# A change to a kernel

A Trainium2 kernel in raw Bass. Each change is traced through the code before it is run; then its result is given, and at the end why.

## The inputs

From the reference program:

~~~python
kernel_name = 'mk_adaln_ffn_d1_seqx_r2_e0f863'
~~~

The reference program's inputs, by name, type and shape:

~~~text
x: float32 [16, 512, 512]
itok_B_0_2: int32 [16]
L0_cond_W1: float32 [512, 128]
L0_cond_b1: float32 [128]
L0_cond_v: float32 [128]
L0_ffn_ln_gamma: float32 [512]
L0_ffn_ln_beta: float32 [512]
L0_ffn_fc1_q: int32 [512, 2048]
L0_ffn_fc1_scales: float32 [4, 2048]
L0_ffn_fc1_bias: float32 [2048]
L0_ffn_fc2_q: int32 [2048, 512]
L0_ffn_fc2_scales: float32 [16, 512]
L0_ffn_fc2_bias: float32 [512]
~~~

## The kernel

This version passes the check below. Parts that the changes do not touch are left out, as marked.

~~~python
from contextlib import ExitStack
import concourse.bass as bass
from concourse import mybir
ALU = mybir.AluOpType
ACT = mybir.ActivationFunctionType
AX_X = mybir.AxisListType.X
F32 = mybir.dt.float32
F32R = mybir.dt.float32r
I32 = mybir.dt.int32
P = 128
NEG = -1e30
EPS = 1e-5
def build(nc, x, itok, cond_w, cond_b, cond_v, gamma, beta, fc1_q, fc1_s, fc1_b, fc2_q, fc2_s, fc2_b, out):
    B, S, D = x.shape
    F = fc1_q.shape[1]
# ... lines 16 to 34 stand in the diff
        w2_lo = sb("w2_lo", [P, NF, D], F32R)
        wc_hi = sb("wc_hi", [P, ND, P], F32R)
        wc_lo = sb("wc_lo", [P, ND, P], F32R)
        hT_hi = sb("hT_hi", [P, ND, S], F32R)
        hT_lo = sb("hT_lo", [P, ND, S], F32R)
        xt = [sb(f"x{p}", [P, NJ, D]) for p in range(2)]
        scratch = sb("scratch", [P, NJ * SLOT])
        xs_hi = sb("xs_hi", [P, D], F32R)
        xs_lo = sb("xs_lo", [P, D], F32R)
        part_hi = sb("part_hi", [P, S], F32R)
        part_lo = sb("part_lo", [P, S], F32R)
        coef_hi = sb("coef_hi", [P, S], F32R)
# ... lines 47 to 65 stand in the diff
        bet = sb("bet", [P, ND])
        b1 = sb("b1", [P, NF])
        b1x = sb("b1x", [P, NF])
        tok_i = sb("tok_i", [P, B], I32)
        tok = sb("tok", [P, B])
        is0 = sb("is0", [P, B])
        is1 = sb("is1", [P, B])
        row_i = sb("row_i", [P, NJ], I32)
        row_f = sb("row_f", [P, NJ])
        row_a = sb("row_a", [P, NJ])
        row_b = sb("row_b", [P, NJ])
        par = sb("par", [P, B, 8])
        cur = sb("cur", [P, 8])
# ... lines 79 to 91 left out
        dcnt = small()
# ... lines 93 to 99 left out
        rstd = [small() for _ in range(2)]
        th = scratch[:, 0:S]
# ... lines 102 to 106 left out
        pooled = [scratch[:, J * SLOT:J * SLOT + D] for J in range(NJ)]
        wc_f = scratch[:, SLOT:SLOT + ND * P]
        def by_block(ap):
            return ap.rearrange("p (j n) -> p j n", j=NJ)
        def f32(ap):
            return ap.bitcast(F32)
        def bank(name):
            return ctx.enter_context(nc.psum_tensor(name, [P, 512], F32))
        z_ps = [bank(f"z_ps{r}") for r in range(NJ)]
        y_ps = [bank(f"y_ps{i}") for i in range(2)]
# ... lines 117 to 133 stand in the diff
        b1_ready = sem("b1_ready")
        xt_tr = sem("xt_tr")
        xt_hi = sem("xt_hi")
        xt_ready = sem("xt_ready")
        at_done = sem("at_done")
        tanh_done = sem("tanh_done")
        sc_mm = sem("sc_mm")
        sc_ready = sem("sc_ready")
        args_ready = sem("args_ready")
        exp_done = sem("exp_done")
# ... lines 144 to 146 left out
        xs_used = sem("xs_used")
        usum_done = sem("usum_done")
        usum_ready = sem("usum_ready")
# ... lines 150 to 165 left out
        fc2_done = sem("fc2_done")
        final_done = sem("final_done")
        LAST = 2 * NF - 4
        PE_PLAN = {3: [("T", 0)], 4: [("AT", 0), ("T", 1)], 5: [("AT", 1), ("T", 2)], 6: [("AT", 2), ("T", 3)],
                   7: [("AT", 3)], 8: [("SC", 0)], 13: [("U", 0)], 14: [("U", 1), ("USUM", 0)], 15: [("U", 2)],
                   16: [("U", 3), ("DSUM", 0)], 17: [("PZ", 0)], 18: [("PZ", 1)], 19: [("PZ", 2)], 20: [("PZ", 3)]}
        ACT_PLAN = {3: [("XT", 0)], 4: [("XT", 1)], 5: [("XT", 2)], 6: [("XT", 3)], 7: [("TANH", 0)],
                    8: [("SC", 0)], 12: [("EXP", 0)], 16: [("U", 0)], 17: [("PZ", 0)], 18: [("PZ", 1)],
                    19: [("PZ", 2)], 20: [("PZ", 3)]}
        DVE_PLAN = {3: [("XT", 0)], 4: [("XT", 1)], 5: [("XT", 2)], 6: [("XT", 3)], 7: [("PAR", 0)],
# ... lines 176 to 184 stand in the diff
            x_dram = x.rearrange("b (j p) d -> (b j) p d", p=P)
# ... lines 186 to 192 stand in the diff
            load_x(0, 0)
            sp.dma_start(wc_f.rearrange("p (c a) -> p c a", c=ND), cond_w.rearrange("(c p) a -> p c a", p=P)).then_inc(const_in, 16)
            sp.dma_start(b1c[:], cond_b.rearrange("(p o) -> p o", o=1)).then_inc(const_in, 16)
            sp.dma_start(v_col[:], cond_v.rearrange("(p o) -> p o", o=1)).then_inc(const_in, 16)
# ... lines 197 to 231 stand in the diff
            for b in (B - 2, B - 1):
                for J in range(NJ):
                    store(b, b % 2, J)
            for J in range(NJ):
                sp.wait_ge(stored[J], 16 * B)
        @block.gpsimd
        def _(pool):
            done = [0]
            def link(ins):
                done[0] += 1
                ins.then_inc(pool_const, 1)
                pool.wait_ge(pool_const, done[0])
            link(nc.gpsimd.memset(ident[:], 0.0))
            link(nc.gpsimd.affine_select(out=ident[:], in_=ident[:], compare_op=ALU.not_equal, fill=1.0, base=0,
                                         pattern=[[-1, P]], channel_multiplier=1))
            link(nc.gpsimd.memset(sgn[:], 0.0))
            link(nc.gpsimd.affine_select(out=sgn[:], in_=sgn[:], compare_op=ALU.is_ge, fill=1.0, base=0,
                                         pattern=[[-1, P]], channel_multiplier=1))
            link(nc.gpsimd.affine_select(out=sgn[:], in_=sgn[:], compare_op=ALU.is_ge, fill=-1.0, base=0,
                                         pattern=[[1, P]], channel_multiplier=-1))
            link(nc.gpsimd.memset(sgn_blk[:], 0.0))
            link(nc.gpsimd.memset(pen_sel[:], 0.0))
            link(nc.gpsimd.memset(pen_own[:], 0.0))
            for q in range(4):
                rows = slice(32 * q, 32 * q + 32)
                link(nc.gpsimd.affine_select(out=sgn_blk[rows, :], in_=sgn_blk[rows, :], compare_op=ALU.is_ge,
                                             fill=1.0, base=0, pattern=[[-1, NJ]], channel_multiplier=1))
                link(nc.gpsimd.affine_select(out=sgn_blk[rows, :], in_=sgn_blk[rows, :], compare_op=ALU.is_ge,
                                             fill=-1.0, base=0, pattern=[[1, NJ]], channel_multiplier=-1))
                link(nc.gpsimd.affine_select(out=pen_sel[rows, :], in_=pen_sel[rows, :], compare_op=ALU.is_equal,
                                             fill=NEG, base=0, pattern=[[1, NJ]], channel_multiplier=-1))
                link(nc.gpsimd.affine_select(out=pen_own[rows, :], in_=pen_own[rows, :], compare_op=ALU.not_equal,
                                             fill=NEG, base=0, pattern=[[1, NJ]], channel_multiplier=-1))
            link(nc.gpsimd.iota(row_i[:], pattern=[[P, NJ]], base=0, channel_multiplier=1))
            link(nc.gpsimd.memset(one_col, 1.0))
            assert done[0] == POOL_CONSTS
# ... lines 268 to 275 stand in the diff
                nc.gpsimd.tensor_tensor(xs_lo[:], xt[p][:, J, :], f32(xs_hi[:]), ALU.subtract).then_inc(xs_ready, 1)
            def add_bias(a, p, J):
                pool.wait_ge(res_added, a * NJ + (J + 1))
                nc.gpsimd.tensor_tensor(xt[p][:, J, :], xt[p][:, J, :], b2h[:], ALU.add).then_inc(bias_added, 1)
            def stage_a(a, p, first=False):
                for n in range(8):
                    split_x(a, p, n)
                if first:
                    pool.wait_ge(bias_in, 16)
                    link(nc.gpsimd.tensor_scalar(b2h[:], b2h[:], 0.5, None, ALU.mult))
# ... lines 286 to 288 left out
            with pool.Fori(0, B // 2 - 1) as i:
                stage_a(i * 2 + 1, 1)
                stage_a(i * 2 + 2, 0)
            stage_a(B - 1, 1)
        @block.scalar
        def _(act):
            def copy(o, i):
                return nc.scalar.activation(o, i, ACT.Copy)
            def xt_hi_part(a, s):
                act.wait_ge(xt_tr, a * NJ + (s + 1))
                if s:
                    act.wait_ge(at_done, a * NJ + s)
                copy(part_hi[:], a_ps[0][:]).then_inc(xt_hi, 1)
            def tanh(a, _):
                act.wait_ge(at_done, a * NJ + NJ)
                nc.scalar.activation(th, a_ps[1][:], ACT.Tanh, bias=b1c[:, 0:1]).then_inc(tanh_done, 1)
            def scores(a, _):
                act.wait_ge(sc_mm, a + 1)
                copy(sc_row, a_ps[0][:]).then_inc(sc_ready, 1)
            def exps(a, _):
# ... lines 309 to 314 left out
            def u_hi_part(a, _):
                act.wait_ge(xs_used, a * 8 + NJ)
                copy(u_rows[:], a_ps[0][:]).then_inc(u_hi, 1)
            def pool_rows(a, J):
# ... lines 319 to 321 left out
                nc.scalar.activation(pooled[J], a_ps[J % 2][:], ACT.Copy, scale=c_row[:, J:J + 1]).then_inc(pooled_done, 1)
            def h_hi_part(a, c):
                if c == 0 and not (isinstance(a, int) and a == 0):
                    act.wait_ge(fc1_done, a * NF)
                act.wait_ge(h_tr, a * ND + (c + 1))
                copy(hT_hi[:, c, :], a_ps[c % 2][:]).then_inc(hT_hi_done, 1)
            steps = {"XT": xt_hi_part, "TANH": tanh, "SC": scores, "EXP": exps, "U": u_hi_part, "PZ": pool_rows}
            def silu(b, k):
                act.wait_ge(fc1_done, b * NF + (k + 1))
# ... lines 331 to 336 stand in the diff
                        silu(b, k)
                    else:
                        act.wait_ge(fc1_done, b * NF + (k + 1))
                        act.wait_ge(split_done, b * NF + (k - 1))
                        nc.scalar.activation(y_f[k % 2][:], y_ps[k % 2][:], ACT.Silu,
                                             bias=b1[:, k:k + 1]).then_inc(silu_done, 1)
# ... lines 343 to 370 stand in the diff
            with act.Fori(1, B // 2 - 1) as i:
                ffn(i * 2, True)
                ffn(i * 2 + 1, True)
            ffn(B - 2, True)
            ffn(B - 1, False)
        @block.vector
        def _(dve):
            v = nc.vector
            done = [0]
            def link(ins):
                done[0] += 1
# ... lines 382 to 388 stand in the diff
            link(v.tensor_copy(wc_flat[0], wc_f))
            link(v.tensor_tensor(wc_flat[1], wc_f, f32(wc_flat[0]), ALU.subtract))
            link(v.tensor_copy(tok[:], tok_i[:]))
            link(v.tensor_scalar(is0[:], tok[:], 0.0, None, ALU.is_equal))
            link(v.tensor_scalar(is1[:], tok[:], 1.0, None, ALU.is_equal))
            link(v.tensor_tensor(par[:, :, 0], is1[:], is0[:], ALU.subtract))
            link(v.tensor_scalar(par[:, :, 1], tok[:], 0.0, NEG, ALU.not_equal, ALU.mult))
            link(v.tensor_scalar(par[:, :, 2], tok[:], 1.0, NEG, ALU.not_equal, ALU.mult))
            link(v.tensor_scalar(par[:, :, 3], par[:, :, 0], 0.0, NEG, ALU.not_equal, ALU.mult))
            dve.wait_ge(pool_const, POOL_CONSTS)
            link(v.tensor_copy(row_f[:], row_i[:]))
            link(v.tensor_scalar(row_a[:], row_f[:], float(S - 2), None, ALU.subtract))
            link(v.tensor_scalar(row_b[:], row_f[:], -1.0, 1.0, ALU.mult, ALU.add))
            for J in range(NJ):
                cnt = par[:, :, 4 + J]
                link(v.tensor_scalar(cnt, is0[:], row_a[:, J:J + 1], float(S - 1), ALU.mult, ALU.add))
                link(v.scalar_tensor_tensor(cnt, is1[:], row_b[:, J:J + 1], cnt, ALU.mult, ALU.add))
            v.tensor_copy(b1[:], b1x[:]).then_inc(consts_ready, 1)
            class Chain:
                def __init__(self, a):
                    self.base, self.n = a * A_STEPS, 0
# ... lines 410 to 413 left out
            def xt_lo_part(a, s, p, ch):
                dve.wait_ge(xt_hi, a * NJ + (s + 1))
                v.tensor_tensor(part_lo[:], a_ps[0][:], f32(part_hi[:]), ALU.subtract).then_inc(xt_ready, 1)
            def params(a, _, p, ch):
                flat = par[:].rearrange("p b k -> p (b k)")
                ch(v.tensor_copy(cur[:], flat[:, bass.ds(a * 8, 8)]))
                ch(v.tensor_scalar(pen_p[:], sgn[:], cur[:, 0:1], NEG, ALU.is_equal, ALU.mult))
                ch(v.tensor_scalar(pen_c[:], sgn_blk[:], cur[:, 0:1], NEG, ALU.is_equal, ALU.mult))
                ch(v.tensor_tensor(pen_c[:], pen_c[:], pen_own[:], ALU.min))
            def scans(a, _, p, ch):
# ... lines 424 to 428 left out
            def columns(a, _, p, ch):
                ch(v.tensor_reduce(blk_max[:], by_block(sc_row), AX_X, ALU.max))
                ch(v.tensor_tensor(by_block(th), by_block(sc_row), ident[:].rearrange("p (o n) -> p o n", o=1).to_broadcast([P, NJ, P]), ALU.mult))
                ch(v.tensor_reduce(s_col[:], by_block(th), AX_X, ALU.add))
                ch(v.tensor_tensor(e_arg[:], s_col[:], blk_max[:], ALU.subtract))
                ch(v.tensor_tensor(m_sel[:], blk_max[:], pen_sel[:], ALU.add))
                ch(v.tensor_reduce(m_col[:], m_sel[:], AX_X, ALU.max))
            def row_max(a, _, p, ch):
                ch(v.tensor_tensor(th, fwd[:, 0:S], bwd[:, 1:S + 1], ALU.max))
                ch(v.tensor_scalar(sc_row, fwd[:, 1:S + 1], cur[:, 1:2], None, ALU.add))
                ch(v.scalar_tensor_tensor(sc_row, bwd[:, 0:S], cur[:, 2:3], sc_row, ALU.add, ALU.max))
                ch(v.scalar_tensor_tensor(sc_row, th, cur[:, 3:4], sc_row, ALU.add, ALU.max))
            def exp_args(a, _, p, ch):
                ch(v.tensor_tensor(by_block(p_f), pen_p[:].rearrange("p (o n) -> p o n", o=1).to_broadcast([P, NJ, P]), by_block(sc_row), ALU.subtract))
                v.tensor_tensor(by_block(c_f), pen_c[:].rearrange("p (n o) -> p n o", o=1).to_broadcast([P, NJ, P]), by_block(sc_row),
                                ALU.subtract).then_inc(args_ready, 1)
            def split_e(a, _, p, ch):
                dve.wait_ge(exp_done, a * 6 + 1)
                flat = e_cols[:].rearrange("p l m -> p (l m)")
                def diag(q):
                    return flat[:, 32 * q:32 * q + (NJ - 1) * (P + 1) + 1:P + 1]
                ch(v.tensor_copy(diag(0), e_f[:]))
                ch(v.tensor_copy(diag(2), e_f[:]))
                ch(v.tensor_tensor(diag(1), e_f[:], f32(diag(0)), ALU.subtract))
                v.tensor_tensor(diag(3), e_f[:], f32(diag(0)), ALU.subtract).then_inc(e_ready, 1)
            def split_pc(a, _, p, ch):
                dve.wait_ge(exp_done, a * 6 + 6)
                ch(v.tensor_copy(part_hi[:], p_f))
                ch(v.tensor_tensor(part_lo[:], p_f, f32(part_hi[:]), ALU.subtract))
                ch(v.tensor_copy(coef_hi[:], c_f))
# ... lines 459 to 469 stand in the diff
                v.tensor_tensor(u_rows[64:, :], a_ps[0][64:, :], f32(u_rows[64:, :]), ALU.subtract).then_inc(u_ready, 1)
            def row_stats(a, J, p, ch):
                dve.wait_ge(pooled_done, a * NJ + (J + 1))
                ch(v.bn_stats(stats[:, J, :], pooled[J]))
                dve.wait_ge(xs_ready, a * 8 + (NJ + J + 1))
                v.tensor_tensor(xt[p][:, J, :], xt[p][:, J, :], pooled[J], ALU.add).then_inc(res_added, 1)
                ch(v.bn_aggr(mv[:, J, :], stats[:, J, :]))
            def row_rstd(a, _, p, ch):
                ch(v.tensor_scalar(ve[:], mv[:, :, 1], EPS, None, ALU.add))
                ch(v.tensor_scalar(rs_i[:].bitcast(I32), ve[:].bitcast(I32), 1, None, ALU.logical_shift_right))
                ch(v.tensor_scalar(rstd[0][:].bitcast(I32), rs_i[:].bitcast(I32), -1.0, float(0x5f3759df), ALU.mult, ALU.add))
                for n in range(3):
                    y, new = rstd[n % 2], rstd[(n + 1) % 2]
                    ch(v.tensor_tensor(nt[:], y[:], y[:], ALU.mult))
                    ch(v.scalar_tensor_tensor(nt[:], nt[:], -0.5, ve[:], ALU.mult, ALU.mult))
                    ch(v.scalar_tensor_tensor(new[:], nt[:], 1.5, y[:], ALU.add, ALU.mult))
            def normalise(a, _, p, ch):
                dve.wait_ge(res_added, a * NJ + NJ)
                for J in range(NJ):
                    v.tensor_scalar(pooled[J], pooled[J], mv[:, J, 0:1], rstd[1][:, J:J + 1], ALU.subtract,
                                    ALU.mult).then_inc(h_ready, 1)
            def h_lo_part(a, c):
                dve.wait_ge(hT_hi_done, a * ND + (c + 1))
                v.tensor_tensor(hT_lo[:, c, :], a_ps[c % 2][:], f32(hT_hi[:, c, :]), ALU.subtract).then_inc(hT_done, 1)
            steps = {"XT": xt_lo_part, "PAR": params, "SCAN": scans, "COLS": columns, "ROWMAX": row_max,
                     "ARGS": exp_args, "E": split_e, "PC": split_pc, "USUM": split_usum, "DSUM": row_scale,
                     "U": split_u, "LN": row_stats, "RSTD": row_rstd, "H": normalise}
            def split_y(b, k):
                dve.wait_ge(silu_done, b * NF + (k + 1))
                if k >= 2 or not (isinstance(b, int) and b == 0):
                    dve.wait_ge(fc2_done, b * NF + (k - 1))
                v.tensor_copy(y_hi[k % 2][:], y_f[k % 2][:]).then_inc(yhi_done, 1)
                dve.wait_ge(yhi_done, b * NF + (k + 1))
                v.tensor_tensor(y_lo[k % 2][:], y_f[k % 2][:], f32(y_hi[k % 2][:]), ALU.subtract).then_inc(split_done, 1)
            def finish(b, p):
                dve.wait_ge(fc2_done, b * NF + NF)
# ... lines 506 to 517 stand in the diff
                if with_a:
                    assert ch.n == A_STEPS, ch.n
# ... lines 520 to 552 stand in the diff
                ffn(i * 2 + 1, 1, True)
            ffn(B - 2, 0, True)
            ffn(B - 1, 1, False)
        @block.tensor
# ... lines 557 to 581 stand in the diff
            def u_sum(a, L, p):
                if L == 0:
                    pe.wait_ge(e_ready, a + 1)
                pe.wait_ge(xs_ready, a * 8 + (L + 1))
                mm(a_ps[0][:], e_cols[:, L, :], xs_hi[:], start=(L == 0), stop=False)
# ... lines 587 to 603 stand in the diff
                if J == 0:
                    pe.wait_ge(u_ready, a + 1)
                elif J == 1:
                    pe.wait_ge(c_ready, a + 1)
                else:
                    pe.wait_ge(pooled_done, a * NJ + (J - 1))
                pe.wait_ge(xs_ready, a * 8 + (NJ + J + 1))
                mm(o, part_hi[:, cols], xs_hi[:], start=True, stop=False)
                mm(o, part_hi[:, cols], xs_lo[:], start=False, stop=False)
                mm(o, part_lo[:, cols], xs_hi[:], start=False, stop=False).then_inc(xs_used, 1)
                mm(o, coef_hi[:, cols], u_rows[:], start=False, stop=False)
                mm(o, coef_lo[:, cols], u_rows[:], start=False, stop=True).then_inc(pz_done, 1)
            def transpose_h(a, c):
                if c == 0:
                    pe.wait_ge(h_ready, a * NJ + NJ)
                if c >= 2:
                    pe.wait_ge(hT_done, a * ND + (c - 1))
                for J in range(NJ):
                    last = nc.tensor.transpose(a_ps[c % 2][:, J * P:(J + 1) * P], pooled[J][:, c * P:(c + 1) * P], ident[:])
                last.then_inc(h_tr, 1)
            steps = {"T": transpose_x, "AT": project, "SC": scores, "U": u_sum, "USUM": e_sums, "DSUM": p_sums,
                     "PZ": pool_block}
            def fc1(b, k):
                if k < 2:
                    pe.wait_ge(hT_done, b * ND + ND)
                if k >= 2 or not (isinstance(b, int) and b == 0):
                    pe.wait_ge(silu_done, b * NF + (k - 1))
                o, cols = y_ps[k % 2][:], slice(k * P, (k + 1) * P)
                for c in range(ND):
                    mm(o, w1_hi[:, c, cols], hT_hi[:, c, :], start=(c == 0), stop=False)
                    mm(o, w1_hi[:, c, cols], hT_lo[:, c, :], start=False, stop=False)
# ... lines 635 to 642 stand in the diff
                    mm(z_ps[r][:], y_hi[k % 2][:, rows], w2_hi[:, k, :], start=(k == 0), stop=False)
                    mm(z_ps[r][:], y_hi[k % 2][:, rows], w2_lo[:, k, :], start=False, stop=False)
                    last = mm(z_ps[r][:], y_lo[k % 2][:, rows], w2_hi[:, k, :], start=False, stop=(k == NF - 1))
                last.then_inc(fc2_done, 1)
            def ffn(b, p, with_a):
                for h in range(LAST):
                    if h % 2 == 0:
                        fc1(b, h // 2 + 2)
                    else:
                        fc2(b, h // 2)
                    if with_a:
                        for name, n in PE_PLAN.get(h, []):
                            steps[name](b + 1, n, 1 - p)
                if with_a:
                    transpose_h(b + 1, 0)
                    transpose_h(b + 1, 1)
                fc2(b, NF - 2)
                if with_a:
                    transpose_h(b + 1, 2)
                    transpose_h(b + 1, 3)
                fc2(b, NF - 1)
                if with_a:
                    fc1(b + 1, 0)
# ... lines 666 to 683 stand in the diff
            ffn(0, 0, True)
            ffn(1, 1, True)
            with pe.Fori(1, B // 2 - 1) as i:
                ffn(i * 2, 0, True)
                ffn(i * 2 + 1, 1, True)
            ffn(B - 2, 0, True)
            ffn(B - 1, 1, False)
_INS = ['x', 'itok_B_0_2', 'L0_cond_W1', 'L0_cond_b1', 'L0_cond_v', 'L0_ffn_ln_gamma', 'L0_ffn_ln_beta',
        'L0_ffn_fc1_q', 'L0_ffn_fc1_scales', 'L0_ffn_fc1_bias', 'L0_ffn_fc2_q', 'L0_ffn_fc2_scales',
        'L0_ffn_fc2_bias']
def kernel(**inputs):
# ... lines 695 to 700 left out
    for name in _INS:
        a = _np.ascontiguousarray(inputs[name])
        arrays[f"in_{name}_dram"] = a
        args.append(nc.dram_tensor(f"in_{name}_dram", a.shape, _mybir.dt.from_np(a.dtype), kind="ExternalInput").ap())
    shape = arrays["in_x_dram"].shape
    args.append(nc.dram_tensor("out_0_dram", shape, _mybir.dt.float32, kind="ExternalOutput").ap())
# ... lines 707 to 709 left out
~~~

## The check

Each version is built for the chip and then run in the instruction-level simulator with its race detector on. The run must end, and the outputs must be finite and agree with the reference within bounds. A version can fail by a data race, a semaphore race, a deadlock, NaN or inf, wrong values, a read of memory that it has not written, or a refusal by the build. The simulator fills memory that was never written with NaN and refuses most reads of bytes that still belong to an earlier tile.

## Change 1, to the kernel above

~~~diff
--- before.py
+++ after.py
@@ -16,19 +16,21 @@
     NJ = S // P
     ND = D // P
     NF = F // P
-    UNIT = 512
-    NQ = F // UNIT
+    NG = NF // ND
     assert cond_w.shape == [D, P] or tuple(cond_w.shape) == (D, P)
     assert S == 512 and D == 512 and NJ == 4 and ND == 4 and NF == 16 and B % 2 == 0
-    NPREP = ND * NQ + NF
     SLOT = 514
     POOL_CONSTS = 26
-    A_STEPS = 47
+    A_STEPS = 49
     with ExitStack() as ctx:
         def sb(name, shape, dt=F32):
             return ctx.enter_context(nc.sbuf_tensor(name, shape, dt))
         def sem(name):
             return ctx.enter_context(nc.semaphore(name))
+        with ExitStack() as raw:
+            q1, s1, q2, s2 = (raw.enter_context(nc.sbuf_tensor(name, shape, dt)) for name, shape, dt in (
+                ("fc1_codes", [P, ND, F], I32), ("fc1_scaled", [P, ND, F], F32),
+                ("fc2_codes", [P, NF, D], I32), ("fc2_scaled", [P, NF, D], F32)))
         w1_hi = sb("w1_hi", [P, ND, F], F32R)
         w1_lo = sb("w1_lo", [P, ND, F], F32R)
         w2_hi = sb("w2_hi", [P, NF, D], F32R)
@@ -47,19 +49,18 @@
         coef_lo = sb("coef_lo", [P, S], F32R)
         e_cols = sb("e_cols", [P, NJ, P], F32R)
         u_rows = sb("u_rows", [P, D], F32R)
-        u_sums = sb("u_sums", [P, 2], F32R)
+        u_sums = sb("u_sums", [P, P], F32R)
         y_f = [sb(f"y_f{i}", [P, S]) for i in range(2)]
         y_hi = [sb(f"y_hi{i}", [P, S], F32R) for i in range(2)]
         y_lo = [sb(f"y_lo{i}", [P, S], F32R) for i in range(2)]
         b2h = sb("b2h", [P, D])
-        stage_s = [y_f[0], y_f[1], b2h, sb("stage_s3", [P, UNIT])]
         ident = sb("ident", [P, P])
         v_bc = sb("v_bc", [P, P])
         sgn = sb("sgn", [P, P])
         sgn_blk = sb("sgn_blk", [P, NJ])
         pen_sel = sb("pen_sel", [P, NJ])
         pen_own = sb("pen_own", [P, NJ])
-        ones2 = sb("ones2", [P, 2], F32R)
+        ones = sb("ones", [P, P], F32R)
         b1c = sb("b1c", [P, 1])
         v_col = sb("v_col", [P, 1])
         gam = sb("gam", [P, ND])
@@ -117,17 +118,15 @@
         a_ps = [bank(f"a_ps{i}") for i in range(2)]
         const_in = sem("const_in")
         bias_in = sem("bias_in")
-        x_in = [sem(f"x_in{J}") for J in range(NJ)]
+        x_in = [[sem(f"x_in{p}_{J}") for J in range(NJ)] for p in range(2)]
         stored = [sem(f"stored{J}") for J in range(NJ)]
         pool_const = sem("pool_const")
         pool_step = sem("pool_step")
         dve_const = sem("dve_const")
         dve_step = sem("dve_step")
         consts_ready = sem("consts_ready")
-        q_in = [sem(f"q_in{j}") for j in range(4)]
-        s_in = [sem(f"s_in{j}") for j in range(4)]
+        w_in = [sem(f"w_in{g}") for g in range(2 * ND)]
         wf_ready = sem("wf_ready")
-        wg_ready = sem("wg_ready")
         whi_ready = sem("whi_ready")
         w_ready = sem("w_ready")
         beta_done = sem("beta_done")
@@ -176,9 +175,20 @@
                     8: [("SCAN", 0)], 9: [("COLS", 0)], 10: [("ROWMAX", 0)], 11: [("ARGS", 0)], 12: [("E", 0)],
                     13: [("PC", 0)], 14: [("USUM", 0)], 16: [("DSUM", 0), ("U", 0)], 17: [("LN", 0)],
                     18: [("LN", 1)], 19: [("LN", 2)], 20: [("LN", 3)], 21: [("RSTD", 0)], 22: [("H", 0)]}
-        def in_order(plan):
-            return [step for h in sorted(plan) for step in plan[h]]
-        stage_q = [xt[1][:, j, :] for j in range(4)]
+        def in_order(plan, units=()):
+            out = list(dict(units).get("first", []))
+            for h in sorted(plan):
+                for step in plan[h]:
+                    out += [step] + list(dict(units).get(step, []))
+            return out
+        DVE_UNITS = {("XT", 3): [("D", 0)], ("ARGS", 0): [("D", 1), ("D", 2)], ("PC", 0): [("L", 0), ("D", 3)],
+                     ("DSUM", 0): [("L", 1)], ("U", 0): [("L", 2)], ("LN", 0): [("D", 4)], ("LN", 1): [("L", 3)],
+                     ("LN", 2): [("D", 5)]}
+        ACT_UNITS = {("SC", 0): [("H", 0)], ("EXP", 0): [("H", 1), ("H", 2)], ("U", 0): [("H", 3)],
+                     ("PZ", 2): [("H", 4)], ("PZ", 3): [("H", 5)]}
+        DVE_LATE = {0: [("L", 5)], 1: [("D", 6)], 2: [("D", 7)], 4: [("L", 6)], 5: [("L", 7)]}
+        ACT_LATE = {2: [("H", 6)], 3: [("H", 7)]}
+        PE_UNITS = {("SC", 0): [("B", 0), ("B", 1), ("B", 2)], ("U", 3): [("B", 3)]}
         block = ctx.enter_context(nc.Block())
         @block.sync
         def _(sp):
@@ -186,7 +196,7 @@
             out_dram = out.rearrange("b (j p) d -> (b j) p d", p=P)
             def load_x(a, p):
                 for J in range(NJ):
-                    sp.dma_start(xt[p][:, J, :], x_dram[bass.ds(a * NJ + J, 1), :, :].rearrange("a p d -> p (a d)")).then_inc(x_in[J], 16)
+                    sp.dma_start(xt[p][:, J, :], x_dram[bass.ds(a * NJ + J, 1), :, :].rearrange("a p d -> p (a d)")).then_inc(x_in[p][J], 16)
             def store(b, p, J):
                 sp.wait_ge(final_done, b * NJ + (J + 1))
                 sp.dma_start(out_dram[bass.ds(b * NJ + J, 1), :, :].rearrange("a p d -> p (a d)"), xt[p][:, J, :]).then_inc(stored[J], 16)
@@ -197,35 +207,22 @@
             sp.dma_start(gam[:], gamma.rearrange("(c p) -> p c", p=P), allow_slow_non_contiguous=True).then_inc(const_in, 16)
             sp.dma_start(bet[:], beta.rearrange("(c p) -> p c", p=P), allow_slow_non_contiguous=True).then_inc(const_in, 16)
             sp.dma_start(b1x[:], fc1_b.rearrange("(c p) -> p c", p=P), allow_slow_non_contiguous=True).then_inc(const_in, 16)
+            sp.dma_start(b2h[:], fc2_b.rearrange("(o d) -> o d", o=1).to_broadcast([P, D])).then_inc(bias_in, 16)
             sp.dma_start(tok_i[:], itok.rearrange("(o d) -> o d", o=1).to_broadcast([P, B])).then_inc(const_in, 16)
-            def load_unit(i, j, q_src, s_src, wait):
-                if wait is not None:
-                    sp.wait_ge(w_ready, i * 4 + (j - 3))
-                    sp.wait_ge(beta_done, wait)
-                sp.dma_start(stage_q[j].bitcast(I32), q_src).then_inc(q_in[j], 16)
-                sp.dma_start(stage_s[j][:], s_src.to_broadcast([P, UNIT])).then_inc(s_in[j], 16)
-            def load_w1(i, wait):
-                for j in range(NQ):
-                    load_unit(i, j, fc1_q[bass.ds(i * P, P), j * UNIT:(j + 1) * UNIT],
-                              fc1_s[bass.ds(i, 1), j * UNIT:(j + 1) * UNIT], i * 4 + (j - 3) if wait else None)
-            def load_w2(i):
-                for j in range(4):
-                    load_unit(i + ND, j, fc2_q[bass.ds((i * 4 + j) * P, P), :],
-                              fc2_s[bass.ds(i * 4 + j, 1), :], ND * NQ)
-            load_w1(0, False)
-            with sp.Fori(1, ND) as i:
-                load_w1(i, True)
-            with sp.Fori(0, NF // 4) as i:
-                load_w2(i)
-            sp.wait_ge(w_ready, NPREP)
-            sp.dma_start(b2h[:], fc2_b.rearrange("(o d) -> o d", o=1).to_broadcast([P, D])).then_inc(bias_in, 16)
+            for c in range(ND):
+                sp.dma_start(q1[:, c, :], fc1_q[c * P:(c + 1) * P, :]).then_inc(w_in[c], 16)
+                sp.dma_start(s1[:, c, :], fc1_s[c:c + 1, :].to_broadcast([P, F])).then_inc(w_in[c], 16)
+            for g in range(ND):
+                rows = slice(g * NG, (g + 1) * NG)
+                sp.dma_start(q2[:, rows, :], fc2_q[g * NG * P:(g + 1) * NG * P, :].rearrange("(k p) d -> p k d", p=P)).then_inc(w_in[ND + g], 16)
+                sp.dma_start(s2[:, rows, :], fc2_s[rows, :].rearrange("(o k) d -> o k d", o=1).to_broadcast([P, NG, D])).then_inc(w_in[ND + g], 16)
             load_x(1, 1)
             def turn(b, p):
                 for J in range(NJ):
                     store(b - 1, p, J)
                 for J in range(NJ):
                     sp.wait_ge(stored[J], b * 16)
-                    sp.dma_start(xt[p][:, J, :], x_dram[bass.ds((b + 1) * NJ + J, 1), :, :].rearrange("a p d -> p (a d)")).then_inc(x_in[J], 16)
+                    sp.dma_start(xt[p][:, J, :], x_dram[bass.ds((b + 1) * NJ + J, 1), :, :].rearrange("a p d -> p (a d)")).then_inc(x_in[p][J], 16)
             with sp.Fori(0, B // 2 - 1) as i:
                 turn(i * 2 + 1, 0)
                 turn(i * 2 + 2, 1)
@@ -268,8 +265,9 @@
             def split_x(a, p, n):
                 J = n % NJ
                 if n < NJ:
-                    pool.wait_ge(x_in[J], a * 16 + 16)
-                pool.wait_ge(xs_used, a * 8 + n)
+                    pool.wait_ge(x_in[p][J], a * 8 + (16 - 8 * p))
+                if n or not isinstance(a, int) or a:
+                    pool.wait_ge(xs_used, a * 8 + n)
                 nc.gpsimd.tensor_tensor(xs_hi[:], xt[p][:, J, :], one_col[:, 0:1].to_broadcast([P, D]),
                                         ALU.mult).then_inc(pool_step, 1)
                 pool.wait_ge(pool_step, a * 8 + (n + 1))
@@ -331,6 +329,13 @@
                 if k >= 2 or not (isinstance(b, int) and b == 0):
                     act.wait_ge(split_done, b * NF + (k - 1))
                 nc.scalar.activation(y_f[k % 2][:], y_ps[k % 2][:], ACT.Silu, bias=b1[:, k:k + 1]).then_inc(silu_done, 1)
+            def w_hi_part(g, _):
+                act.wait_ge(wf_ready, g + 1)
+                if g < ND:
+                    nc.scalar.activation(w1_hi[:, g, :], s1[:, g, :], ACT.Copy, scale=gam[:, g:g + 1]).then_inc(whi_ready, 1)
+                else:
+                    rows = slice((g - ND) * NG, (g - ND + 1) * NG)
+                    nc.scalar.activation(w2_hi[:, rows, :], s2[:, rows, :], ACT.Copy, scale=0.5).then_inc(whi_ready, 1)
             def ffn(b, with_a, first=False):
                 for k in range(2):
                     if first:
@@ -343,28 +348,23 @@
                 for h in range(LAST):
                     if h % 2 == 0:
                         silu(b, h // 2 + 2)
+                    if first:
+                        for _, g in ACT_LATE.get(h, []):
+                            w_hi_part(g, 0)
                     if with_a:
                         for name, n in ACT_PLAN.get(h, []):
                             steps[name](b + 1, n)
                 if with_a:
                     for c in range(ND):
                         h_hi_part(b + 1, c)
-            def split_w(i, j, dst):
-                act.wait_ge(wg_ready, i * 4 + (j + 1))
-                copy(dst, stage_s[j][:]).then_inc(whi_ready, 1)
-            w1_flat = w1_hi[:].rearrange("p c f -> p (c f)")
-            w2_flat = w2_hi[:].rearrange("p c f -> p (c f)")
             act.wait_ge(consts_ready, 1)
-            for name, n in in_order(ACT_PLAN):
-                steps[name](0, n)
+            for name, n in in_order(ACT_PLAN, ACT_UNITS):
+                if name == "H":
+                    w_hi_part(n, 0)
+                else:
+                    steps[name](0, n)
             for c in range(ND):
                 h_hi_part(0, c)
-            with act.Fori(0, ND) as i:
-                for j in range(NQ):
-                    split_w(i, j, w1_flat[:, bass.ds(i * F + j * UNIT, UNIT)])
-            with act.Fori(0, NF // 4) as i:
-                for j in range(4):
-                    split_w(i + ND, j, w2_flat[:, bass.ds((i * 4 + j) * D, D)])
             act.wait_ge(b1_ready, 1)
             ffn(0, True, True)
             ffn(1, True)
@@ -382,7 +382,7 @@
                 ins.then_inc(dve_const, 1)
                 dve.wait_ge(dve_const, done[0])
             link(v.memset(f32(e_cols[:]), 0.0))
-            link(v.memset(f32(ones2[:]), 1.0))
+            link(v.memset(f32(ones[:]), 1.0))
             dve.wait_ge(const_in, 16 * 7)
             link(v.tensor_copy(v_bc[:], v_col[:, 0:1].to_broadcast([P, P])))
             wc_flat = [t[:].rearrange("p c a -> p (c a)") for t in (wc_hi, wc_lo)]
@@ -459,11 +459,13 @@
                 v.tensor_tensor(coef_lo[:], c_f, f32(coef_hi[:]), ALU.subtract).then_inc(pc_ready, 1)
             def split_usum(a, _, p, ch):
                 dve.wait_ge(usum_done, a + 1)
-                ch(v.tensor_copy(u_sums[:], a_ps[1][:, 0:2]))
-                v.tensor_tensor(u_sums[64:, :], a_ps[1][64:, 0:2], f32(u_sums[64:, :]), ALU.subtract).then_inc(usum_ready, 1)
+                ch(v.tensor_copy(u_sums[:], a_ps[1][:, 0:P]))
+                v.tensor_tensor(u_sums[64:, :], a_ps[1][64:, 0:P], f32(u_sums[64:, :]), ALU.subtract).then_inc(usum_ready, 1)
             def row_scale(a, _, p, ch):
                 dve.wait_ge(dsum_done, a + 1)
-                ch(v.tensor_tensor(dcnt[:], a_ps[1][:, 2:2 + 2 * NJ:2], cur[:, 4:4 + NJ], ALU.mult))
+                ch(v.tensor_tensor(by_block(th), by_block(a_ps[1][:]), ident[:].rearrange("p (o n) -> p o n", o=1).to_broadcast([P, NJ, P]), ALU.mult))
+                ch(v.tensor_reduce(dcnt[:], by_block(th), AX_X, ALU.add))
+                ch(v.tensor_tensor(dcnt[:], dcnt[:], cur[:, 4:4 + NJ], ALU.mult))
                 v.reciprocal(c_row[:], dcnt[:]).then_inc(c_ready, 1)
             def split_u(a, _, p, ch):
                 dve.wait_ge(u_hi, a + 1)
@@ -506,12 +508,30 @@
                 for r in range(NJ):
                     dve.wait_ge(bias_added, b * NJ + (r + 1))
                     v.tensor_tensor(xt[p][:, r, :], z_ps[r][:], xt[p][:, r, :], ALU.add).then_inc(final_done, 1)
-            def ffn(b, p, with_a):
+            def w_views(g):
+                if g < ND:
+                    return q1[:, g, :], s1[:, g, :], w1_hi[:, g, :], w1_lo[:, g, :], gam[:, g:g + 1]
+                rows = slice((g - ND) * NG, (g - ND + 1) * NG)
+                return tuple(t[:, rows, :].rearrange("p k d -> p (k d)") for t in (q2, s2, w2_hi, w2_lo)) + (0.5,)
+            def dequantise(g):
+                q, sc, _, _, _ = w_views(g)
+                dve.wait_ge(w_in[g], 32)
+                v.scalar_tensor_tensor(sc, q, -128.0, sc, ALU.add, ALU.mult).then_inc(wf_ready, 1)
+            def w_lo_part(g):
+                _, wf, hi, lo, factor = w_views(g)
+                dve.wait_ge(whi_ready, g + 1)
+                if g < ND:
+                    dve.wait_ge(beta_done, g + 1)
+                v.scalar_tensor_tensor(lo, wf, factor, f32(hi), ALU.mult, ALU.subtract).then_inc(w_ready, 1)
+            def ffn(b, p, with_a, first=False):
                 ch = Chain(b + 1)
                 split_y(b, 0)
                 for h in range(2 * NF - 3):
                     if h % 2 == 0:
                         split_y(b, h // 2 + 1)
+                    if first:
+                        for name, g in DVE_LATE.get(h, []):
+                            (dequantise if name == "D" else w_lo_part)(g)
                     if with_a:
                         for name, n in DVE_PLAN.get(h, []):
                             steps[name](b + 1, n, 1 - p, ch)
@@ -520,33 +540,21 @@
                     for c in range(ND):
                         h_lo_part(b + 1, c)
                 finish(b, p)
-            def prep(i, j, hi, lo, scale):
-                q = stage_q[j]
-                dve.wait_ge(q_in[j], i * 16 + 16)
-                dve.wait_ge(s_in[j], i * 16 + 16)
-                v.scalar_tensor_tensor(q, q.bitcast(I32), -128.0, stage_s[j][:], ALU.add, ALU.mult).then_inc(wf_ready, 1)
-                dve.wait_ge(wf_ready, i * 4 + (j + 1))
-                v.tensor_scalar(stage_s[j][:], q, scale, None, ALU.mult).then_inc(wg_ready, 1)
-                dve.wait_ge(whi_ready, i * 4 + (j + 1))
-                v.tensor_tensor(lo, stage_s[j][:], f32(hi), ALU.subtract).then_inc(w_ready, 1)
             ch = Chain(0)
-            for name, n in in_order(DVE_PLAN):
-                steps[name](0, n, 0, ch)
+            for name, n in in_order(DVE_PLAN, DVE_UNITS):
+                if name == "D":
+                    dequantise(n)
+                elif name == "L":
+                    w_lo_part(n)
+                else:
+                    steps[name](0, n, 0, ch)
+                if (name, n) == ("L", 3):
+                    link(v.tensor_reduce(b1x[:], y_ps[0][:, 0:ND * NF].rearrange("p (c k) -> p k c", c=ND), AX_X, ALU.add))
+                    v.tensor_tensor(b1[:], b1[:], b1x[:], ALU.add).then_inc(b1_ready, 1)
             for c in range(ND):
                 h_lo_part(0, c)
-            flat = [t[:].rearrange("p c f -> p (c f)") for t in (w1_hi, w1_lo, w2_hi, w2_lo)]
-            with dve.Fori(0, ND) as i:
-                for j in range(NQ):
-                    at = bass.ds(i * F + j * UNIT, UNIT)
-                    prep(i, j, flat[0][:, at], flat[1][:, at], gam[:, bass.ds(i, 1)])
-            dve.wait_ge(beta_done, ND * NQ)
-            link(v.tensor_reduce(b1x[:], y_ps[0][:, 0:ND * NF].rearrange("p (c k) -> p k c", c=ND), AX_X, ALU.add))
-            v.tensor_tensor(b1[:], b1[:], b1x[:], ALU.add).then_inc(b1_ready, 1)
-            with dve.Fori(0, NF // 4) as i:
-                for j in range(4):
-                    at = bass.ds((i * 4 + j) * D, D)
-                    prep(i + ND, j, flat[2][:, at], flat[3][:, at], 0.5)
-            ffn(0, 0, True)
+            w_lo_part(4)
+            ffn(0, 0, True, True)
             ffn(1, 1, True)
             with dve.Fori(1, B // 2 - 1) as i:
                 ffn(i * 2, 0, True)
@@ -557,25 +565,24 @@
         def _(pe):
             mm = nc.tensor.matmul
             def transpose_x(a, s, p):
-                pe.wait_ge(x_in[s], a * 16 + 16)
+                if s == 0:
+                    for J in range(NJ):
+                        pe.wait_ge(x_in[p][J], a * 8 + (16 - 8 * p))
                 if s:
                     pe.wait_ge(xt_ready, a * NJ + s)
                 elif not isinstance(a, int):
                     pe.wait_ge(hT_done, a * ND - 1)
-                for c in range(ND):
-                    last = nc.tensor.transpose(a_ps[0][:, c * P:(c + 1) * P], xt[p][:, s, c * P:(c + 1) * P], ident[:])
+                for J in range(NJ):
+                    last = nc.tensor.transpose(a_ps[0][:, J * P:(J + 1) * P], xt[p][:, J, s * P:(s + 1) * P], ident[:])
                 last.then_inc(xt_tr, 1)
             def project(a, s, p):
                 pe.wait_ge(xt_ready, a * NJ + (s + 1))
                 if s == 0 and not isinstance(a, int):
                     pe.wait_ge(hT_done, a * ND)
-                o = a_ps[1][:, s * P:(s + 1) * P]
-                for c in range(ND):
-                    cols = slice(c * P, (c + 1) * P)
-                    mm(o, wc_hi[:, c, :], part_hi[:, cols], start=(c == 0), stop=False)
-                    mm(o, wc_hi[:, c, :], part_lo[:, cols], start=False, stop=False)
-                    last = mm(o, wc_lo[:, c, :], part_hi[:, cols], start=False, stop=(c == ND - 1))
-                last.then_inc(at_done, 1)
+                o = a_ps[1][:]
+                mm(o, wc_hi[:, s, :], part_hi[:], start=(s == 0), stop=False)
+                mm(o, wc_hi[:, s, :], part_lo[:], start=False, stop=False)
+                mm(o, wc_lo[:, s, :], part_hi[:], start=False, stop=(s == ND - 1)).then_inc(at_done, 1)
             def scores(a, _, p):
                 pe.wait_ge(tanh_done, a + 1)
                 mm(a_ps[0][:], v_bc[:], th, start=True, stop=True).then_inc(sc_mm, 1)
@@ -587,17 +594,15 @@
                 mm(a_ps[0][:], e_cols[:, L, :], xs_lo[:], start=False, stop=(L == NJ - 1)).then_inc(xs_used, 1)
             def e_sums(a, _, p):
                 for L in range(NJ):
-                    last = mm(a_ps[1][:, 0:2], e_cols[:, L, :], ones2[:], start=(L == 0), stop=(L == NJ - 1))
+                    last = mm(a_ps[1][:, 0:P], e_cols[:, L, :], ones[:], start=(L == 0), stop=(L == NJ - 1))
                 last.then_inc(usum_done, 1)
             def p_sums(a, _, p):
                 pe.wait_ge(pc_ready, a + 1)
                 pe.wait_ge(usum_ready, a + 1)
-                for J in range(NJ):
-                    o, cols = a_ps[1][:, 2 + 2 * J:4 + 2 * J], slice(J * P, (J + 1) * P)
-                    mm(o, part_hi[:, cols], ones2[:], start=True, stop=False)
-                    mm(o, part_lo[:, cols], ones2[:], start=False, stop=False)
-                    mm(o, coef_hi[:, cols], u_sums[:], start=False, stop=False)
-                    last = mm(o, coef_lo[:, cols], u_sums[:], start=False, stop=True)
+                mm(a_ps[1][:], ones[:], part_hi[:], start=True, stop=False)
+                mm(a_ps[1][:], ones[:], part_lo[:], start=False, stop=False)
+                mm(a_ps[1][:], u_sums[:], coef_hi[:], start=False, stop=False)
+                last = mm(a_ps[1][:], u_sums[:], coef_lo[:], start=False, stop=True)
                 last.then_inc(dsum_done, 1)
             def pool_block(a, J, p):
                 o, cols = a_ps[J % 2][:], slice(J * P, (J + 1) * P)
@@ -635,8 +640,10 @@
                     last = mm(o, w1_lo[:, c, cols], hT_hi[:, c, :], start=False, stop=(c == ND - 1))
                 last.then_inc(fc1_done, 1)
             def fc2(b, k):
+                if isinstance(b, int) and b == 0 and k % NG == 0:
+                    pe.wait_ge(w_ready, ND + k // NG + 1)
                 pe.wait_ge(split_done, b * NF + (k + 1))
-                if k == 0:
+                if k == 0 and not (isinstance(b, int) and b == 0):
                     pe.wait_ge(final_done, b * NJ)
                 for r in range(NJ):
                     rows = slice(r * P, (r + 1) * P)
@@ -666,18 +673,20 @@
                     fc1(b + 1, 1)
             pe.wait_ge(consts_ready, 1)
             pe.wait_ge(pool_const, POOL_CONSTS)
-            for name, n in in_order(PE_PLAN):
-                steps[name](0, n, 0)
+            def times_beta(c):
+                pe.wait_ge(wf_ready, c + 1)
+                for k in range(NF):
+                    last = mm(y_ps[0][:, c * NF + k:c * NF + k + 1], s1[:, c, k * P:(k + 1) * P], bet[:, c:c + 1],
+                              start=True, stop=True)
+                last.then_inc(beta_done, 1)
+            for name, n in in_order(PE_PLAN, PE_UNITS):
+                if name == "B":
+                    times_beta(n)
+                else:
+                    steps[name](0, n, 0)
             for c in range(ND):
                 transpose_h(0, c)
-            with pe.Fori(0, ND) as i:
-                for j in range(NQ):
-                    pe.wait_ge(wf_ready, i * 4 + (j + 1))
-                    for t in range(UNIT // P):
-                        last = mm(y_ps[0][:, bass.ds(i * NF + (j * 4 + t), 1)], stage_q[j][:, t * P:(t + 1) * P],
-                                  bet[:, bass.ds(i, 1)], start=True, stop=True)
-                    last.then_inc(beta_done, 1)
-            pe.wait_ge(w_ready, NPREP)
+            pe.wait_ge(w_ready, ND)
             pe.wait_ge(b1_ready, 1)
             fc1(0, 0)
             fc1(0, 1)
~~~

### Trace

1. Diff in order.
- Setup: `A_STEPS` 47 to 49. Scoped `q1, s1, q2, s2` (32 KiB per partition each) are allocated before `w1_hi`, `w1_lo`, `w2_hi`, `w2_lo`.
- Tensors: `u_sums` and `ones` become [P,P]; `stage_s3` goes.
- Semaphores: `x_in[p][J]`, `w_in[8]`; `wg_ready`, `q_in` and `s_in` go.
- Plans: unit tables interleave D/H/L/B work.
- SP: weight loads without waits, `b2h` and `load_x(1,1)` early.
- Pool: new `x_in` threshold.
- ACT: `w_hi_part`. DVE: `dequantise`, `w_lo_part`, `row_scale`, `split_usum`, b1 fold.
- PE: `transpose_x`/`project` by D chunk, `e_sums`, `p_sums`, `times_beta`, `fc2` waits.

2. Do the scoped tensors clash with the weights? The `with ExitStack() as raw` block closes before `w1_hi` is made, so the four regions are freed and the next four tensors, of identical sizes and order, take those bytes: q1=w1_hi, s1=w1_lo, q2=w2_hi, s2=w2_lo. Chunk g: w1 [P,4,2048] matches q1 [P,4,2048]; w2 [P,16,512] matches q2. The alias is therefore chunk for chunk, and ordering must protect each chunk. Space falls by about 1 KiB (two times 504 B added, 2048 B removed).

3. Chunk life, g=0. Two DMAs add 32 to `w_in[0]`; D waits `w_in[g], 32`, the full total. D writes `sc` in place from q and sc, then wf_ready=1. H waits `wf_ready, g + 1` and writes w1_hi, the q1 bytes already consumed. L waits `whi_ready, g + 1`, so ACT has read s1, and `beta_done, g + 1`, so PE has read s1; it then writes lo over s1 elementwise in place. For g=4..7 PE does not read s2, so no beta wait is due. L's read of D's output on the same engine is covered by wf_ready to H to whi_ready. Values: hi=round(s1*gam), lo=s1*gam-hi, factor 0.5 for w2, as before.

4. Are the shared counters raised in index order? DVE: D0, D1, D2, L0, D3, L1, L2, D4, L3, D5, L4, then L5, D6, D7, L6, L7. D runs 0..7 and L 0..7 in order. ACT H0..H7 in order; PE B0..B3 in order. One engine raises each, so thresholds name the right chunk.

5. Can the prologue lock?
- ACT H0 needs D0, issued after XT3. EXP needs ARGS. H1 and H2 need D1 and D2, which follow ARGS before E.
- PE B0..B2 precede U0 and need D2 only. L0 needs H0 and B0.
- PE B3 needs D3, which DVE issues before USUM; usum_done needs only U0, U1. DSUM then runs.
- L1 needs H1, B1. ACT U needs U3, then H3 needs D3. L2 needs H2.
- ACT H4, after PZ2, needs D4, issued after LN0. L3 needs H3, B3.
- H5 needs D5, after LN2, which needs pooled_done 3 from PZ2. L4 needs H4.
No cycle.

6. Late units in ffn(0). L5 at DVE h=0 needs H5, already issued. H6 at ACT h=2 needs D6 at DVE h=1, behind split_y(1), whose silu(1) precedes. H7 at h=3 needs D7 after split_y(2), needing silu(2) and fc2_done 1. fc2(0,0) waits w_ready 5, satisfied by L4. L6 and L7 at h=4, 5 need H6, H7. fc2 at k=4, 8, 12 waits 6, 7, 8. `split_y(3)` needs fc2_done 2, reached at k=1 with w_ready 5. It flows.

7. `x_in[p][J]`: p=0 gives a=0:16, a=2:32; p=1 gives a=1:16, a=3:32. Each reload follows `stored[J]`, so only one load is in flight per semaphore. That separation is needed now that load_x(1,1) runs beside load_x(0,0). `const_in` still gets seven DMAs: wc_f, b1c, v_col, gam, bet, b1x, tok_i. `b2h` is no longer staging, and Pool halves it after bias_in.

8. Does the transposed loop keep the product? T(s) puts xt[:,J,s cols] transposed at J*128, giving chunk s of D against 512 rows. `project` accumulates s=0..3 in all of a_ps[1], start at s=0. T writes a_ps[0], another bank, so its bit clearing leaves the open group intact; the Trainium skill's PSUM page confines `first_mm` to its own bank. T(s=0) waits all four x_in. part_hi reuse waits at_done a*4+s. tanh waits all four.

9. Sums: e_sums gives 128 equal columns. `p_sums` with `ones` and `u_sums` stationary puts the sum for column n on every partition; the ident mask picks n=J*128+p, and the reduce gives dcnt[p,J], as the old form did. p_sums starts over a_ps[1] after usum_ready, so both DVE reads are over. Chain steps for `row_scale` go 1 to 3, matching 49. The tensor_tensor has one PSUM input, which the engine allows.

10. Is `th` live at DSUM? th overlaps pooled[0], but ACT's pooled[0] follows PZ0, which waits u_ready, issued by DVE after DSUM. p_f and c_f are last read by PC; dsum_done depends on pc_ready, so even an overlap is ordered. Their exact place is in left-out lines, but this ordering covers it. pool_block(1) into a_ps[1] waits c_ready, behind the chained reads.

11. Beta: B(c) writes y_ps[0] columns c*16+k, each start=True with no later accumulation, so cleared bits do no harm. L3 waits beta_done 4 before the reduce of columns 0..63 to b1x [P,16]. `b1` was copied earlier on DVE with only consts_ready; ACT waits that, then xt_hi returns to DVE, which orders it. fc1(0,0) reuses y_ps[0] after b1_ready; ACT reads b1 after the same.

12. Legality: `w_hi_part` uses a [P,1] scale pointer as pooled rows do; gam and bet are loaded before consts_ready, which ACT and PE wait for. Int32 with fp32 inputs in `dequantise` is the old `prep` form. The bitcast of flattened w2 views is contiguous per partition. No operand stands out.

13. The riskiest access is `w_lo_part` writing over s1 while PE and ACT may read it; `dve.wait_ge(beta_done, g + 1)` and the whi_ready wait close it. The remaining doubt is use of handles after their scope closes. No fault was found, so a pass is forecast.

Verdict before the run: it passes the check (chance of passing: 82 in 100).

### Result

The version passed the check.

## Why change 1 passed

A near version failed with a semaphore race:

~~~text
SemaphoreRace: SP (I-80) increments semaphore 102:x_in0 from 16 to 32 and is not ordered after Pool (I-348)'s wait for it >= 16, which can be met by SP (I-52) (incremented it to 16) and also by this update: on hardware the wait may pass after either.
~~~

From that version to this one (the hunks that bear on the fault; 8 others are left out):

~~~diff
--- before.py
+++ after.py
@@ -119,5 +119,5 @@
         const_in = sem("const_in")
         bias_in = sem("bias_in")
-        x_in = [sem(f"x_in{J}") for J in range(NJ)]
+        x_in = [[sem(f"x_in{p}_{J}") for J in range(NJ)] for p in range(2)]
         stored = [sem(f"stored{J}") for J in range(NJ)]
         pool_const = sem("pool_const")
@@ -195,5 +197,5 @@
             def load_x(a, p):
                 for J in range(NJ):
-                    sp.dma_start(xt[p][:, J, :], x_dram[bass.ds(a * NJ + J, 1), :, :].rearrange("a p d -> p (a d)")).then_inc(x_in[J], 16)
+                    sp.dma_start(xt[p][:, J, :], x_dram[bass.ds(a * NJ + J, 1), :, :].rearrange("a p d -> p (a d)")).then_inc(x_in[p][J], 16)
             def store(b, p, J):
                 sp.wait_ge(final_done, b * NJ + (J + 1))
@@ -221,5 +223,5 @@
                 for J in range(NJ):
                     sp.wait_ge(stored[J], b * 16)
-                    sp.dma_start(xt[p][:, J, :], x_dram[bass.ds((b + 1) * NJ + J, 1), :, :].rearrange("a p d -> p (a d)")).then_inc(x_in[J], 16)
+                    sp.dma_start(xt[p][:, J, :], x_dram[bass.ds((b + 1) * NJ + J, 1), :, :].rearrange("a p d -> p (a d)")).then_inc(x_in[p][J], 16)
             with sp.Fori(0, B // 2 - 1) as i:
                 turn(i * 2 + 1, 0)
@@ -264,5 +266,5 @@
                 J = n % NJ
                 if n < NJ:
-                    pool.wait_ge(x_in[J], a * 16 + 16)
+                    pool.wait_ge(x_in[p][J], a * 8 + (16 - 8 * p))
                 if n or not isinstance(a, int) or a:
                     pool.wait_ge(xs_used, a * 8 + n)
@@ -561,5 +568,5 @@
                 if s == 0:
                     for J in range(NJ):
-                        pe.wait_ge(x_in[J], a * 16 + 16)
+                        pe.wait_ge(x_in[p][J], a * 8 + (16 - 8 * p))
                 if s:
                     pe.wait_ge(xt_ready, a * NJ + s)
~~~

The near version broke at the input semaphore. The change drops `sp.wait_ge(w_ready, NPREP)` ahead of `load_x(1, 1)`. In the old kernel that wait ordered batch 1's loads after the prologue's waits on batch 0, because `w_ready` rises only after DVE's prologue, whose LN steps wait for Pool's `xs_ready`.

SP now issues both batches' loads with no wait between them. In the near version both incremented the same `x_in[J]`. The message reports this: SP (I-80) takes `x_in0` from 16 to 32, not ordered after Pool (I-348)'s wait for >= 16, which I-52 was meant to satisfy.

The passing version has `x_in[p][J]`, with the wait `a * 8 + (16 - 8 * p)`: 16 for a=0 and a=1, 32 for a=2 and a=3. Within one parity, the next load follows `stored[J]`. That store follows `final_done`, which needs `bias_added`, which Pool raises after its wait.

The rule comes from the message. The Trainium skill's DMA page gives the matching chip hazard: a later DMA's early engine increments can fill the count while the earlier one has not landed. The check here runs in the simulator, not on a chip. Eight other hunks between the two versions are not printed; the message names only `x_in0`.

The trace in hindsight. The forecast was right. Step 7 decided it: it recounts 16, 32, 16, 32, and says the separation is needed because `load_x(1, 1)` now runs beside `load_x(0, 0)`, which is the near version's fault. Step 13 named a different access as riskiest, the overwrite of `s1`, and closed it with lines that do order it.

Recounted: seven `const_in` DMAs, 47 + 2 = 49 chain steps, 1008 B added against 2048 B removed.

Step 5's "EXP needs ARGS" rests on left-out lines of `exps`, and step 10 relies on order because the places of `p_f` and `c_f` are left out. The pass settles for the build and the simulator the doubt over handles used after their scope closes.

To carry over. When a change removes a wait that held back the second buffer's load, check whether both buffers' DMAs increment one semaphore, and whether a wait for the first count can be met by the second load.
